# A change to a kernel

A Trainium2 kernel in raw Bass. Each change is traced through the code before it is run; then its result is given, and at the end why.

## The inputs

From the reference program:

~~~python
kernel_name = 'mk_gnn_resnorm_d1_gnn_r8_8547be'
_drawn_inputs = setup_inputs
def setup_inputs(seed: int=0):
    np.random.seed(seed)
    _w = jnp.asarray
    def _rec_inputs():
        import jax
        import jax.numpy as jnp
        _gk = jax.random.key(seed)
        x = -0.0001006 + 1 * jax.random.normal(jax.random.fold_in(_gk, 1), (12500, 96), jnp.float32)
        _s = jax.random.randint(jax.random.fold_in(_gk, 2), (200000,), 0, 12500, jnp.int32)
        _d = jax.random.randint(jax.random.fold_in(_gk, 3), (200000,), 0, 12500, jnp.int32)
        _loop = jnp.arange(12500, dtype=jnp.int32)
        src = jnp.concatenate([_s, _d, _loop])
        dst = jnp.concatenate([_d, _s, _loop])
        _o = jnp.argsort(dst, stable=True)
        src = src[_o]
        dst = dst[_o]
        edge_attr_96 = 5.93493e-05 + 1.00006 * jax.random.normal(jax.random.fold_in(_gk, 11), (412500, 96), jnp.float32)
        return (x, src, dst, edge_attr_96)
    x, src, dst, edge_attr_96 = _rec_inputs()
    def _L0_gnn_setup():
        import jax, jax.numpy as jnp
        import numpy as np
        N_NODES = 6250
        N_EDGES = 100000
        IN_DIM = 96
        NUM_HEADS = 8
        HEAD_DIM = IN_DIM // NUM_HEADS
        key = jax.random.key(seed)
        ks = jax.random.split(key, 11)
        s = 1.0 / np.sqrt(IN_DIM)
        return {'x': jax.random.normal(ks[0], (N_NODES, IN_DIM), dtype=jnp.float32), 'edge_index': jax.random.randint(ks[1], (2, N_EDGES), 0, N_NODES, dtype=jnp.int64), 'edge_attr': jax.random.normal(ks[2], (N_EDGES, IN_DIM), dtype=jnp.float32), 'Wq': jax.random.normal(ks[3], (IN_DIM, IN_DIM), dtype=jnp.float32) * s, 'bq': jax.random.normal(ks[4], (IN_DIM,), dtype=jnp.float32) * s, 'Wk': jax.random.normal(ks[5], (IN_DIM, IN_DIM), dtype=jnp.float32) * s, 'bk': jax.random.normal(ks[6], (IN_DIM,), dtype=jnp.float32) * s, 'We': jax.random.normal(ks[7], (IN_DIM, IN_DIM), dtype=jnp.float32) * s, 'be': jax.random.normal(ks[8], (IN_DIM,), dtype=jnp.float32) * s, 'Wv': jax.random.normal(ks[9], (IN_DIM, IN_DIM), dtype=jnp.float32) * s, 'bv': jax.random.normal(ks[10], (IN_DIM,), dtype=jnp.float32) * s}
    _L0_gnn_all = _L0_gnn_setup()
    _L0_gnn_in = {k: v for k, v in _L0_gnn_all.items() if k in ('Wq', 'bq', 'Wk', 'bk', 'We', 'be', 'Wv', 'bv')}
    del _L0_gnn_all
    return {'x': x, 'src': src, 'dst': dst, 'edge_attr_96': edge_attr_96, 'L0_gnn_Wq': _L0_gnn_in['Wq'], 'L0_gnn_bq': _L0_gnn_in['bq'], 'L0_gnn_Wk': _L0_gnn_in['Wk'], 'L0_gnn_bk': _L0_gnn_in['bk'], 'L0_gnn_We': _L0_gnn_in['We'], 'L0_gnn_be': _L0_gnn_in['be'], 'L0_gnn_Wv': _L0_gnn_in['Wv'], 'L0_gnn_bv': _L0_gnn_in['bv']}
def setup_inputs(seed=0):
    import zlib
    import numpy as np
    out = dict(_drawn_inputs(seed))
    spreads = {}
    factors = {}
    for name, (base, spread) in spreads.items():
        noise = np.random.default_rng([zlib.crc32(name.encode()), seed]).standard_normal(out[name].shape)
        drawn = base * np.exp(spread * noise) if base else spread * noise
        out[name] = jnp.asarray(drawn.astype(out[name].dtype))
    for name, factor in factors.items():
        out[name] = (out[name] * factor).astype(out[name].dtype)
    return out
~~~

## The kernel

This version passes the check below. Parts that the changes do not touch are left out, as marked.

~~~python
from contextlib import ExitStack
import concourse.bass as bass
from concourse import mybir
ALU = mybir.AluOpType
ACT = mybir.ActivationFunctionType
AX_X = mybir.AxisListType.X
F32 = mybir.dt.float32
BF16 = mybir.dt.bfloat16
I32 = mybir.dt.int32
I16 = mybir.dt.int16
P = 128
HEADS = 8
G = 4
CHUNK = P * G
WIN = 32
WIN_SHIFT = 5
PARTS = 3
SEL = WIN * PARTS
RING = 8
HALF = RING // 2
NP = 125
NP16 = 112
BATCH = 4
NOWHERE = -1.0e6
def at_least(engine, sem, value):
    if not (isinstance(value, int) and value <= 0):
        engine.wait_ge(sem, value)
def run_steps(engine, step, chunks, lag, round_values=None, from_round=0):
    rounds = (chunks - 1) // RING
    if from_round == 0:
        for s in range(RING):
            step(s, s, None)
    with engine.Fori(1, rounds) as i:
        values = [None] * RING if round_values is None else round_values(i)
        for u in range(RING):
            step(i * RING + u, u, values[u])
    for s in range(rounds * RING, chunks + lag):
        step(s, s % RING, None)
def run_batches(engine, step, batches, lag, shift=0, after_first=None, before_last=None):
    rounds = (batches - 1 - shift) // 4
    for b in range(4 + shift):
        step(b, b % 4)
    if after_first is not None:
        after_first()
    with engine.Fori(1, rounds) as i:
        for u in range(4):
            step(i * 4 + u + shift, (u + shift) % 4)
    if before_last is not None:
        before_last()
    for b in range(rounds * 4 + shift, batches + lag):
        step(b, b % 4)
def gnn_kernel(nc, x, src, dst, edge_attr, Wq, bq, Wk, bk, We, be, Wv, bv, out):
    N, D = x.shape
    E = src.shape[0]
    HD = D // HEADS
    DA = D + 1
    DZ = D + HEADS
    C = (E + CHUNK - 1) // CHUNK
    FULL = E // CHUNK
    DUP = C * CHUNK - E
    NQ = 115
    NJ = FULL // NQ
    TILES = N // NP
    N_PAD = (N + WIN + P - 1) // P * P
    QSCALE = float(HD) ** -0.5
    EPS_LN = 1e-5
    assert NQ * NJ == FULL and FULL == C - 1 and NP * TILES == N and DUP % G == 0
    BATCHES = TILES // BATCH
# ... lines 69 to 71 left out
    kv_dram = nc.dram_tensor("kv_table", (N, 2 * D), F32)
    q_dram = nc.dram_tensor("q_table", (N_PAD * PARTS, D), BF16)
    dst16_dram = nc.dram_tensor("dst_by_chunk", (C * CHUNK,), I16)
    base_dram = nc.dram_tensor("chunk_base", (C,), I32)
    extra_dram = nc.dram_tensor("chunk_extra_windows", (C,), I32)
    with ExitStack() as ctx:
        def sb(name, shape, dt=F32):
            return ctx.enter_context(nc.sbuf_tensor(name, shape, dt))
        def sem(name):
            return ctx.enter_context(nc.semaphore(name))
# ... lines 82 to 87 left out
        ident = sb("ident", [P, P])
        w_kvq = sb("w_kvq", [DA, 3 * D])
        w_e = sb("w_e", [DA, D])
# ... lines 91 to 113 left out
        ea = sb("ea", [P, RING, G, D])
# ... lines 115 to 118 left out
        eaT = sb("eaT", [DA, 2, CHUNK])
        away = sb("away", [SEL, CHUNK], BF16)
        ohT = sb("ohT", [SEL, 2, CHUNK], BF16)
        oh = sb("oh", [P, 2, G, WIN])
        kqe = sb("kqe", [P, G, D])
        raw_score = sb("raw_score", [P, G * HEADS])
        score = sb("score", [P, 2, G * HEADS])
        msg = sb("msg", [P, 2, G, DZ])
# ... lines 127 to 141 left out
        bank = [ctx.enter_context(nc.psum_tensor(f"bank{i}", [P, 512], F32)) for i in range(8)]
        eaT_ps, e_ps, q_ps, sum_ps = bank[0:2], bank[2:4], bank[4:6], bank[6:8]
        iota_made = sem("iota_made")
        ident_step = sem("ident_step")
# ... lines 146 to 173 left out
        node_id_ready = sem("node_id_ready")
        dst_turned = sem("dst_turned")
        rel_made = sem("rel_made")
        most_ready = sem("most_ready")
        acc_zeroed = sem("acc_zeroed")
        ea_in = [sem(f"ea_in{i}") for i in range(RING)]
        dst_b_in = [sem(f"dst_b_in{i}") for i in range(2)]
        q_win_in = [sem(f"q_win_in{i}") for i in range(RING)]
        src_idx_in = [sem(f"src_idx_in{i}") for i in range(2)]
        loads_allowed = sem("loads_allowed")
        slots_taken = sem("slots_taken")
        kv_in = [sem(f"kv_in{i}") for i in range(RING)]
        ea_turned = sem("ea_turned")
        eaT_copied = sem("eaT_copied")
        e_ready = sem("e_ready")
        away_done = sem("away_done")
        ohT_built = sem("ohT_built")
        q_ready = sem("q_ready")
        kq_done = sem("kq_done")
        kqe_done = sem("kqe_done")
        heads_summed = sem("heads_summed")
        score_ready = sem("score_ready")
        exp_done = sem("exp_done")
        oh_built = sem("oh_built")
        msg_ready = sem("msg_ready")
        sums_ready = sem("sums_ready")
        acc_added = sem("acc_added")
        f_ea_in = sem("f_ea_in")
        f_src_in = sem("f_src_in")
        f_dst_in = sem("f_dst_in")
        f_q_win_in = sem("f_q_win_in")
        f_kv_in = sem("f_kv_in")
        f_turned = sem("f_turned")
        f_eaT_copied = sem("f_eaT_copied")
        f_e_ready = sem("f_e_ready")
        f_id_set = sem("f_id_set")
        f_ohT_built = sem("f_ohT_built")
        f_q_added = sem("f_q_added")
# ... lines 212 to 244 left out
        NODE_PARTS = [(0, NP16), (NP16, NP)]
        def landed_half(engine, c, u):
            if isinstance(c, int):
                engine.wait_ge(dst_b_in[u // HALF], 16 * (c // RING + 1))
            else:
                engine.wait_ge(dst_b_in[u // HALF], (c - u) * (16 // RING) + 16)
        def landed(engine, sems, c, u, per_load):
            if isinstance(c, int):
                engine.wait_ge(sems[u], per_load * (c // RING + 1))
            else:
                engine.wait_ge(sems[u], (c - u) * (per_load // RING) + per_load)
        IN_TAB = "these tables hold a chunk's least destination and how many further windows it has"
        def load_bases(engine, first):
            return nc.values_load_multi_w_load_instructions(
                base_tab[0:1, bass.ds(first, RING)], engines=(engine.engine,), min_val=0, max_val=N - 1,
                skip_runtime_bounds_check_because=IN_TAB)[1]
        def taken(engine, sem, value=1):
            engine.wait_ge(sem, value)
            engine.sem_clear(sem)
        f_looked = sem("f_looked")
        def further_pass(engine, chunk, every=None):
            reach = engine.value_load(most[0:1, 0:1], min_val=0, max_val=N // WIN)
            with engine.If(reach > 0):
                with engine.Fori(0, C) as c:
                    if every is not None:
                        every(c)
                    extra = engine.value_load(extra_tab[0:1, bass.ds(c, 1)], min_val=0, max_val=N // WIN)
                    with engine.If(extra > 0):
                        chunk(c, extra)
                    engine.sem_inc(f_looked, 1)
        def wait_all(engine, sems):
            for u in range(4):
                engine.wait_ge(sems[u], 32 * ((BATCHES - u + 3) // 4))
        def wait_batch(engine, sems, b, u):
            engine.wait_ge(sems[u], 32 * (b // 4 + 1) if isinstance(b, int) else (b - u) * 8 + 32)
        def within(node):
            return nc.s_assert_within(node, 0, N - 1, skip_runtime_bounds_check_because=
                                      "a chunk's windows end with the one that holds its greatest destination")
        def load_x(engine, b, h):
            for lo, hi in NODE_PARTS:
                engine.dma_start(x_in[lo:hi, h, :, :], x_t[lo:hi, bass.ds(b * BATCH, BATCH), :]).then_inc(x_in_landed[h], 16)
        block = ctx.enter_context(nc.Block())
        @block.sync
        def _(sp):
            def load_sources(s, h):
                count = min(HALF, C - s) if isinstance(s, int) else HALF
                whole = count - 1 if isinstance(s, int) and s + count == C else count
                sp.dma_start(src_idx[:, h * HALF:h * HALF + whole, :], src[bass.ds(s * CHUNK, whole * CHUNK)].rearrange(
                    "(c p g) -> p c g", p=P, g=G)).then_inc(src_idx_in[h], 16)
                if whole < count:
                    sp.dma_start(src_idx[:, h * HALF + whole, :], src[E - CHUNK:E].rearrange(
                        "(p g) -> p g", g=G)).then_inc(src_idx_in[h], 16)
            def node_batch(b, u):
                sp.wait_ge(kv_evac, (b + 1) * 2)
                for lo, hi in NODE_PARTS:
                    sp.dma_start(kv_t[lo:hi, bass.ds(b * BATCH, BATCH), :], kv_out[lo:hi, u, :, :]).then_inc(kv_stored[u], 16)
# ... lines 301 to 307 left out
            def load_edges(s, u, first_edge):
                sp.dma_start(ea[:, u, :, :], edge_attr[bass.ds(first_edge, CHUNK), :].rearrange(
                    "(p g) d -> p g d", g=G)).then_inc(ea_in[u], 16)
            def load_queries(u, base):
                sp.dma_start(q_win[:, u, :], q_dram[bass.ds(base * PARTS, SEL), :]).then_inc(q_win_in[u], 16)
            def load_destinations(s, h):
                count = min(HALF, C - s) if isinstance(s, int) else HALF
                sp.dma_start(dst_b[:, h * HALF:h * HALF + count, :], dst16_dram[bass.ds(s * CHUNK, count * CHUNK)].rearrange(
                    "(a c r) -> a c r", a=1, c=count).to_broadcast((SEL, count, CHUNK))).then_inc(dst_b_in[h], 16)
            def step(s, u, base):
                first_edge = E - CHUNK if isinstance(s, int) and s == C - 1 else s * CHUNK
                if base is None:
                    base = sp.value_load(base_tab[0:1, bass.ds(s, 1)], min_val=0, max_val=N - 1)
                used = s - (HALF if u % HALF == 0 else RING - 1)
                at_least(sp, ea_turned, used)
                at_least(sp, kq_done, used)
                sp.sem_inc(loads_allowed, 1)
                if u % HALF == 0:
                    load_sources(s, u // HALF)
                    load_destinations(s, u // HALF)
                load_edges(s, u, first_edge)
                load_queries(u, base)
            for u in range(RING):
                load_edges(u, u, u * CHUNK)
            sp.wait_ge(dst16_stored, 32)
            for h in range(2):
                load_destinations(h * HALF, h)
            def store_queries(b, u):
                sp.wait_ge(q_parts_ready, b + 1)
                for lo, hi in NODE_PARTS:
                    sp.dma_start(q_t[lo:hi, bass.ds(b * BATCH, BATCH), :, :], q_out[lo:hi, u, :, :, :]).then_inc(q_stored[u], 16)
# ... lines 339 to 341 left out
            wait_all(sp, q_stored)
            first_bases = load_bases(sp, 0)
            for u in range(RING):
                load_queries(u, first_bases[u])
            run_steps(sp, step, C, 0, lambda i: load_bases(sp, i * RING), from_round=1)
            sp.wait_ge(most_ready, 1)
            def first_edge_of(c):
                return nc.s_assert_within(c * CHUNK - (c // (C - 1)) * DUP, 0, E - CHUNK,
                                          skip_runtime_bounds_check_because="c is below C")
            def gathered(c):
                sp.dma_start(src_idx[:, 0, :], src[bass.ds(first_edge_of(c), CHUNK)].rearrange(
                    "(p g) -> p g", g=G)).then_inc(f_src_in, 16)
                sp.wait_ge(f_kv_in, (c + 1) * (16 * G))
            def further(c, extra):
                base = sp.value_load(base_tab[0:1, bass.ds(c, 1)], min_val=0, max_val=N - 1)
                first_edge = first_edge_of(c)
                sp.dma_start(ea[:, 0, :, :], edge_attr[bass.ds(first_edge, CHUNK), :].rearrange(
                    "(p g) d -> p g d", g=G)).then_inc(f_ea_in, 16)
                sp.dma_start(dst_b[:, 0, :], dst16_dram[bass.ds(c * CHUNK, CHUNK)].rearrange(
                    "(a r) -> a r", a=1).to_broadcast((SEL, CHUNK))).then_inc(f_dst_in, 16)
                sp.dma_start(q_win[:, 0, :], q_dram[bass.ds(base * PARTS, SEL), :]).then_inc(f_q_win_in, 16)
                with sp.Fori(0, extra) as j:
                    taken(sp, f_load_go)
                    row = within(base + (j + 1) * WIN)
                    sp.dma_start(q_win[:, 0, :], q_dram[bass.ds(row * PARTS, SEL), :]).then_inc(f_q_win_in, 16)
                taken(sp, f_chunk_done)
            sp.wait_ge(acc_added, C)
            further_pass(sp, further, gathered)
            def load_res(b, u):
                for lo, hi in NODE_PARTS:
                    sp.dma_start(x_res[lo:hi, u, :, :], x_t[lo:hi, bass.ds(b * BATCH, BATCH), :]).then_inc(x_res_in[u], 16)
            def output(b, u):
                if not isinstance(b, int) or b + 1 < BATCHES:
                    at_least(sp, res_added, b - 2)
                    load_res(b + 1, (u + 1) % 4)
                if not isinstance(b, int) or b >= 2:
                    v = (u - 2) % 4
                    sp.wait_ge(y_ready, b - 1)
                    for lo, hi in NODE_PARTS:
                        sp.dma_start(out_t[lo:hi, bass.ds((b - 2) * BATCH, BATCH), :], y[lo:hi, v, :, :]).then_inc(y_stored[v], 16)
# ... lines 382 to 386 left out
        def _(pool):
# ... lines 388 to 398 left out
            pool.wait_ge(ones_ready, 2)
            nc.gpsimd.memset(eaT[D:DA, :, :], 1.0).then_inc(ones_ready, 1)
            pool.wait_ge(ones_ready, 3)
            nc.gpsimd.memset(accT[:, N:N_PAD], 0.0).then_inc(acc_zeroed, 1)
# ... lines 403 to 422 left out
            wait_all(pool, kv_stored)
            def step(s, u, _):
                at_least(pool, msg_ready, s - RING + 1)
                if u % HALF == 0:
                    if isinstance(s, int):
                        pool.wait_ge(src_idx_in[u // HALF], 16 * (s // RING + 1 + (s + HALF >= C)))
                    else:
                        pool.wait_ge(src_idx_in[u // HALF], (s - u) * (16 // RING) + 16)
                pool.sem_inc(slots_taken, 1)
                for g in range(G):
                    pool.indirect_dma_start(kv[:, u, g, :], None, kv_dram[:, :],
                                            bass.IndirectOffsetOnAxis(ap=src_idx[:, u, g:g + 1], axis=0)
                                            ).then_inc(kv_in[u], 16)
            run_steps(pool, step, C, 0)
            def gather(c):
                taken(pool, f_src_in, 16)
                for g in range(G):
                    pool.indirect_dma_start(kv[:, 0, g, :], None, kv_dram[:, :],
                                            bass.IndirectOffsetOnAxis(ap=src_idx[:, 0, g:g + 1], axis=0)
                                            ).then_inc(f_kv_in, 16)
            def further(c, extra):
                pool.sem_inc(f_looked, 1)
# ... lines 445 to 447 left out
        def _(pe):
            pe.wait_ge(ident_ready, 1)
            def node_batch(b, u):
                h = u % 2
                if not isinstance(b, int) or b < BATCHES:
                    wait_batch(pe, x_in_landed, b, u)
                    at_least(pe, x_copied, b - 1)
                    for j in range(BATCH):
                        last = nc.tensor.transpose(bank[h][0:D, j * NP:(j + 1) * NP], x_in[0:NP, u, j, :],
                                                   ident[0:NP, 0:NP])
                    last.then_inc(x_turned, 1)
                if not isinstance(b, int) or b >= 1:
                    if isinstance(b, int) and b == 1:
                        pe.wait_ge(ones_ready, 1)
# ... lines 462 to 465 left out
                    pe.wait_ge(x_copied, b)
                    at_least(pe, kv_evac, (m - 1) * 2)
                    for j in range(BATCH):
                        out_ps = bank[2 + 2 * (1 - h) + j // 2][0:NP, j % 2 * 2 * D:(j % 2 + 1) * 2 * D]
                        last = nc.tensor.matmul(out_ps, xT[:, (m * BATCH + j) * NP:(m * BATCH + j + 1) * NP], w_kvq[:, 0:2 * D],
                                                start=True, stop=True)
                        if j % 2 == 1:
                            last.then_inc(kv_done, 1)
            def turn_destinations():
                pe.wait_ge(dst_float, 1)
                for j in range(NJ):
                    at_least(pe, rel_made, j - 1)
                    rows = dst_nat[:, j * CHUNK:(j + 1) * CHUNK].rearrange("q (p g) -> q g p", g=G)
                    for g in range(G):
                        last = nc.tensor.transpose(bank[6 + j % 2][:, g * NQ:(g + 1) * NQ], rows[:, g, :], ident[0:NQ, 0:NQ])
                    last.then_inc(dst_turned, 1)
            for b in range(BATCHES + 1):
                node_batch(b, b % 4)
                if b == 4:
                    turn_destinations()
            def query_batch(b, u):
                at_least(pe, q_first_off, b - 3)
                for j in range(BATCH):
                    last = nc.tensor.matmul(bank[2 + u][0:NP, j * D:(j + 1) * D], xT[:, (b * BATCH + j) * NP:(b * BATCH + j + 1) * NP],
                                            w_kvq[:, 2 * D:3 * D], start=True, stop=True)
                last.then_inc(q_done, 1)
            pe.wait_ge(w_q_scaled, 1)
            pe.wait_ge(kv_evac, 2 * BATCHES)
            for b in range(BATCHES):
                query_batch(b, b % 4)
            pe.wait_ge(q_first_off, BATCHES)
            pe.wait_ge(rel_made, NJ + 1)
            pe.wait_ge(w_e_in, 32)
            pe.wait_ge(ones_ready, 3)
            def step(s, u, _):
                c, v = s - 1, (u - 1) % RING
                turning = not isinstance(s, int) or s < C
                projecting = not isinstance(s, int) or 0 <= c < C
                if turning:
                    landed(pe, ea_in, s, u, 16)
                if projecting:
                    pe.wait_ge(eaT_copied, c + 1)
                    at_least(pe, kqe_done, c - 1)
                for g in range(G):
                    if turning:
                        turned = nc.tensor.transpose(eaT_ps[u % 2][0:D, g * P:(g + 1) * P], ea[:, u, g, :], ident[:, :])
                    if projecting:
                        projected = nc.tensor.matmul(e_ps[v % 2][:, g * D:(g + 1) * D], eaT[:, v % 2, g * P:(g + 1) * P],
                                                     w_e[:, :], start=True, stop=True)
                if turning:
                    turned.then_inc(ea_turned, 1)
                if projecting:
                    projected.then_inc(e_ready, 1)
                    pe.wait_ge(ohT_built, c + 1)
                    landed(pe, q_win_in, c, v, 16)
                    sel = ohT[:, v % 2, :].rearrange("n (p g) -> n g p", g=G)
                    for g in range(G):
                        last = nc.tensor.matmul(q_ps[v % 2][:, g * D:(g + 1) * D], sel[:, g, :], q_win[:, v, :],
                                                start=(g == 0), stop=(g == G - 1), skip_group_check=True)
                    last.then_inc(q_ready, 1)
                c, v = s - 3, (u - 3) % RING
                if not isinstance(s, int) or 0 <= c < C:
                    pe.wait_ge(msg_ready, c + 1)
                    pe.wait_ge(oh_built, c + 1)
                    at_least(pe, acc_added, c - 1)
                    for g in range(G):
                        last = nc.tensor.matmul(sum_ps[v % 2][0:DZ, 0:WIN], msg[:, v % 2, g, :], oh[:, v % 2, g, :],
                                                start=(g == 0), stop=(g == G - 1))
                    last.then_inc(sums_ready, 1)
            run_steps(pe, step, C, 3)
            def further(c, extra):
                sel = f_ohT[:, :].rearrange("n (p g) -> n g p", g=G)
                def add_queries(first):
                    taken(pe, f_ohT_built)
                    taken(pe, f_q_win_in, 16)
                    for g in range(G):
                        last = nc.tensor.matmul(q_ps[0][:, g * D:(g + 1) * D], sel[:, g, :], q_win[:, 0, :],
                                                start=first and g == 0, stop=(g == G - 1), skip_group_check=True)
                    last.then_inc(f_q_added, 1)
                taken(pe, f_ea_in, 16)
                for g in range(G):
                    last = nc.tensor.transpose(eaT_ps[0][0:D, g * P:(g + 1) * P], ea[:, 0, g, :], ident[:, :])
                last.then_inc(f_turned, 1)
                taken(pe, f_eaT_copied)
                for g in range(G):
                    last = nc.tensor.matmul(e_ps[0][:, g * D:(g + 1) * D], eaT[:, 0, g * P:(g + 1) * P], w_e[:, :],
                                            start=True, stop=True)
                last.then_inc(f_e_ready, 1)
                add_queries(True)
                with pe.Fori(0, extra) as j:
                    add_queries(False)
                taken(pe, f_msg_ready)
                with pe.Fori(0, extra) as j:
                    taken(pe, f_oh_built)
                    for g in range(G):
                        last = nc.tensor.matmul(sum_ps[0][0:DZ, 0:WIN], msg[:, 0, g, :], f_oh[:, g, :],
                                                start=(g == 0), stop=(g == G - 1))
                    last.then_inc(f_sums_ready, 1)
                    taken(pe, f_acc_added)
                pe.sem_inc(f_chunk_done, 1)
                pe.sem_inc(f_chunk_done_act, 1)
            pe.wait_ge(most_ready, 1)
            further_pass(pe, further)
            def turn_back(b, u):
                h = u % 2
                pe.wait_ge(accP_copied, b + 1)
                at_least(pe, y_attended, b - 1)
                for j in range(BATCH):
                    last = nc.tensor.transpose(bank[h][0:NP, j * DZ:(j + 1) * DZ], accP[:, h, j, :], ident[0:DZ, 0:DZ])
                last.then_inc(acc_turned, 1)
            run_batches(pe, turn_back, BATCHES, 0)
        @block.scalar
        def _(act):
# ... lines 579 to 586 left out
            act.dma_start(dst_end[:, :], dst[E - CHUNK:E].rearrange("(p g) -> p g", g=G)).then_inc(ends_in, 16)
            act.dma_start(w_e[0:D, :], We[:, :]).then_inc(w_e_in, 16)
            act.dma_start(w_e[D:DA, :], be.rearrange("(a d) -> a d", a=1)).then_inc(w_e_in, 16)
            def node_batch(b, u):
                h = u % 2
                if not isinstance(b, int) or b < BATCHES:
                    act.wait_ge(x_turned, b + 1)
                    if not isinstance(b, int) or b + 4 < BATCHES:
                        load_x(act, b + 4, u)
                    nc.scalar.copy(xT[0:D, bass.ds(b * (BATCH * NP), BATCH * NP)], bank[h][0:D, 0:BATCH * NP]).then_inc(x_copied, 1)
                if not isinstance(b, int) or b >= 1:
                    m, um = b - 1, (u - 1) % 4
                    if not isinstance(b, int) or m >= 4:
                        wait_batch(act, kv_stored, m - 4, um)
                    for k in range(2):
                        act.wait_ge(kv_done, m * 2 + k + 1)
                        nc.scalar.copy(kv_out[0:NP, um, 2 * k:2 * k + 2, :],
                                       bank[2 + 2 * (1 - h) + k][0:NP, 0:4 * D].rearrange("p (j d) -> p j d", d=2 * D)).then_inc(kv_evac, 1)
            run_batches(act, node_batch, BATCHES, 1, 1)
            def query_batch(b, u):
                if not isinstance(b, int) or b < BATCHES:
                    act.wait_ge(q_done, b + 1)
                    if not isinstance(b, int) or b >= 4:
                        wait_batch(act, q_stored, b - 4, u)
                    nc.scalar.copy(q_out[0:NP, u, :, 0, :], bank[2 + u][0:NP, 0:BATCH * D].rearrange(
                        "p (j d) -> p j d", d=D)).then_inc(q_first, 1)
                if not isinstance(b, int) or b >= 1:
                    act.wait_ge(q_first_off, b)
                    nc.scalar.copy(q_out[0:NP, (u - 1) % 4, :, 1, :], q_rest[0:NP, (u - 1) % 2, :, :]).then_inc(q_second, 1)
            run_batches(act, query_batch, BATCHES, 1, 1)
            act.wait_ge(node_id_ready, 1)
            def step(s, u, _):
                if not isinstance(s, int) or s < C:
                    act.wait_ge(ea_turned, s + 1)
                    at_least(act, e_ready, s - 1)
                    nc.scalar.copy(eaT[0:D, u % 2, :], eaT_ps[u % 2][0:D, :]).then_inc(eaT_copied, 1)
                    if u % HALF == 0:
                        landed_half(act, s, u)
                    at_least(act, ohT_built, s)
                    nc.scalar.activation(away[:, :], dst_b[:, u, :], ACT.Abs,
                                         bias=minus_id[:, bass.ds(s, 1)]).then_inc(away_done, 1)
                    act.wait_ge(away_done, s + 1)
                    at_least(act, q_ready, s - 1)
                    nc.scalar.activation(ohT[:, u % 2, :], away[:, :], ACT.Relu, bias=1.0, scale=-1.0).then_inc(ohT_built, 1)
                c, v = s - 2, (u - 2) % RING
                if not isinstance(s, int) or 0 <= c < C:
                    act.wait_ge(score_ready, c + 1)
                    at_least(act, acc_added, c - 1)
                    nc.scalar.activation(msg[:, v % 2, :, D:DZ],
                                         score[:, v % 2, :].rearrange("p (g h) -> p g h", g=G), ACT.Exp).then_inc(exp_done, 1)
            run_steps(act, step, C, 2)
            def further(c, extra):
                taken(act, f_turned)
                nc.scalar.copy(eaT[0:D, 0, :], eaT_ps[0][0:D, :]).then_inc(f_eaT_copied, 1)
                taken(act, f_score_ready)
                nc.scalar.activation(msg[:, 0, :, D:DZ], score[:, 0, :].rearrange("p (g h) -> p g h", g=G),
                                     ACT.Exp).then_inc(f_exp_done, 1)
                taken(act, f_chunk_done_act)
            act.wait_ge(most_ready, 1)
            further_pass(act, further)
            acc_cols = accT[0:DZ, 0:N].rearrange("f (p t) -> f t p", t=TILES)
            act.wait_ge(acc_added, C)
            def collect(b, h):
                at_least(act, acc_turned, b - 1)
                nc.scalar.copy(accP[:, h, :, :], acc_cols[:, bass.ds(b * BATCH, BATCH), :]).then_inc(accP_copied, 1)
            def output(b, u):
                if not isinstance(b, int) or b + 1 < BATCHES:
                    collect(b + 1, (u + 1) % 2)
                if not isinstance(b, int) or b >= 2:
                    v = (u - 2) % 4
                    act.wait_ge(coef_ready, b - 1)
                    for j in range(BATCH):
                        last = nc.scalar.activation(y[0:NP, v, j, :], y[0:NP, v, j, :], ACT.Identity,
                                                    scale=std_inv[0:NP, v % 2, j:j + 1], bias=shift[0:NP, v % 2, j:j + 1])
                    last.then_inc(y_ready, 1)
                if not isinstance(b, int) or 1 <= b <= BATCHES:
                    v = (u - 1) % 4
                    act.wait_ge(var_ready, b)
                    at_least(act, std_inverted, b - 2)
                    nc.scalar.activation(std[0:NP, v % 2, :], var[0:NP, v % 2, :], ACT.Sqrt).then_inc(rooted, 1)
                if not isinstance(b, int) or b < BATCHES:
                    act.wait_ge(mean_ready, b + 1)
                    at_least(act, sq_summed, b - 1)
                    for j in range(BATCH):
                        last = nc.scalar.activation(ysq[0:NP, u % 2, j, :], y[0:NP, u, j, :], ACT.Square,
                                                    bias=minus_mean[0:NP, u, j:j + 1])
                    last.then_inc(squared, 1)
            collect(0, 0)
            run_batches(act, output, BATCHES, 2)
        @block.vector
        def _(dve):
# ... lines 678 to 682 left out
            nc.vector.tensor_copy(sel_row[:, :], sel_row_i[:, :]).then_inc(ident_step, 1)
            nc.vector.tensor_tensor(ident[:, :], iota[:, :], part[:, 0:1].to_broadcast((P, P)), ALU.is_equal).then_inc(ident_ready, 1)
            dve.wait_ge(w_kvq_in, 16 * 6)
            nc.vector.tensor_scalar(w_kvq[:, 2 * D:3 * D], w_kvq[:, 2 * D:3 * D], QSCALE, None, ALU.mult).then_inc(w_q_scaled, 1)
# ... lines 687 to 720 left out
            def query_batch(b, u):
                if not isinstance(b, int) or b < BATCHES:
                    dve.wait_ge(q_first, b + 1)
                    at_least(dve, q_parts_ready, b - 1)
                    nc.vector.tensor_tensor(q_rest[0:NP, u % 2, :, :], bank[2 + u][0:NP, 0:BATCH * D].rearrange("p (j d) -> p j d", d=D),
                                            q_out[0:NP, u, :, 0, :], ALU.subtract).then_inc(q_first_off, 1)
                    nc.vector.memset(accT[:, b * BATCH * NP:(b + 1) * BATCH * NP], 0.0).then_inc(acc_zeroed, 1)
                if not isinstance(b, int) or b >= 1:
                    dve.wait_ge(q_second, b)
                    nc.vector.tensor_tensor(q_out[0:NP, (u - 1) % 4, :, 2, :], q_rest[0:NP, (u - 1) % 2, :, :],
                                            q_out[0:NP, (u - 1) % 4, :, 1, :], ALU.subtract).then_inc(q_parts_ready, 1)
            for b in range(BATCHES + 1):
                query_batch(b, b % 4)
            dve.wait_ge(acc_zeroed, 1 + BATCHES)
            def step(s, u, base):
                a, m, n = s - 2, s - 3, s - 4
                ua, um, un = (u - 2) % RING, (u - 3) % RING, (u - 4) % RING
                scores = not isinstance(s, int) or 0 <= a < C
                messages = not isinstance(s, int) or 0 <= m < C
                sums = not isinstance(s, int) or 0 <= n < C
                if scores:
                    dve.wait_ge(q_ready, a + 1)
                    landed(dve, kv_in, a, ua, 16 * G)
                    at_least(dve, heads_summed, a)
                    nc.vector.tensor_tensor(kqe[:, :, :], kv[:, ua, :, 0:D],
                                            q_ps[ua % 2][:, 0:G * D].rearrange("p (g d) -> p g d", g=G), ALU.mult).then_inc(kq_done, 1)
                if messages:
                    at_least(dve, sums_ready, m - 1)
                    nc.vector.tensor_tensor(oh[:, um % 2, :, :], iota[:, 0:WIN].unsqueeze(1).to_broadcast((P, G, WIN)),
                                            rel[:, bass.ds(m * G, G)].unsqueeze(2).to_broadcast((P, G, WIN)),
                                            ALU.is_equal).then_inc(oh_built, 1)
                if scores:
                    dve.wait_ge(kq_done, a + 1)
                    dve.wait_ge(e_ready, a + 1)
                    nc.vector.tensor_tensor(kqe[:, :, :], kqe[:, :, :],
                                            e_ps[ua % 2][:, 0:G * D].rearrange("p (g d) -> p g d", g=G), ALU.mult).then_inc(kqe_done, 1)
                if messages:
                    dve.wait_ge(exp_done, m + 1)
                    nc.vector.tensor_tensor(msg[:, um % 2, :, 0:D].rearrange("p g (h d) -> p g h d", d=HD),
                                            kv[:, um, :, D:2 * D].rearrange("p g (h d) -> p g h d", d=HD),
                                            msg[:, um % 2, :, D:DZ].unsqueeze(3).to_broadcast((P, G, HEADS, HD)),
                                            ALU.mult).then_inc(msg_ready, 1)
                if scores:
                    dve.wait_ge(kqe_done, a + 1)
                    at_least(dve, score_ready, a)
                    nc.vector.tensor_reduce(raw_score[:, :], kqe[:, :, :].rearrange("p g (h d) -> p (g h) d", d=HD),
                                            AX_X, ALU.add).then_inc(heads_summed, 1)
                if sums:
                    if base is None:
                        base = dve.value_load(base_tab[0:1, bass.ds(n, 1)], min_val=0, max_val=N - 1)
                    dve.wait_ge(sums_ready, n + 1)
                    at_least(dve, acc_added, n)
                    acc = accT[0:DZ, bass.ds(base, WIN)]
                    nc.vector.tensor_tensor(acc, sum_ps[un % 2][0:DZ, 0:WIN], acc, ALU.add).then_inc(acc_added, 1)
                if scores:
                    dve.wait_ge(heads_summed, a + 1)
                    at_least(dve, exp_done, a - 1)
                    nc.vector.tensor_scalar(score[:, ua % 2, :], raw_score[:, :], -5.0, 5.0, ALU.max, ALU.min).then_inc(score_ready, 1)
            run_steps(dve, step, C, 4, lambda i: load_bases(dve, i * RING - 4))
            def further(c, extra):
                base = dve.value_load(base_tab[0:1, bass.ds(c, 1)], min_val=0, max_val=N - 1)
                def find_queries():
                    taken(dve, f_id_set)
                    nc.vector.tensor_tensor(f_ohT[:, :], dst_b[:, 0, :], f_node_id[:, 0:1].to_broadcast((SEL, CHUNK)),
                                            ALU.is_equal).then_inc(f_ohT_built, 1)
                    taken(dve, f_q_added)
                nc.vector.tensor_scalar(f_node_id[:, :], minus_id[:, bass.ds(c, 1)], -1.0, None, ALU.mult).then_inc(f_id_set, 1)
                taken(dve, f_dst_in, 16)
                find_queries()
                with dve.Fori(0, extra) as j:
                    dve.sem_inc(f_load_go, 1)
                    nc.vector.tensor_scalar(f_node_id[:, :], f_node_id[:, :], float(WIN), None, ALU.add).then_inc(f_id_set, 1)
                    find_queries()
                dve.wait_ge(f_kv_in, (c + 1) * (16 * G))
                nc.vector.tensor_tensor(kqe[:, :, :], kv[:, 0, :, 0:D],
                                        q_ps[0][:, 0:G * D].rearrange("p (g d) -> p g d", g=G), ALU.mult).then_inc(f_kq_done, 1)
                taken(dve, f_kq_done)
                taken(dve, f_e_ready)
                nc.vector.tensor_tensor(kqe[:, :, :], kqe[:, :, :],
                                        e_ps[0][:, 0:G * D].rearrange("p (g d) -> p g d", g=G), ALU.mult).then_inc(f_kqe_done, 1)
                taken(dve, f_kqe_done)
                nc.vector.tensor_reduce(raw_score[:, :], kqe[:, :, :].rearrange("p g (h d) -> p (g h) d", d=HD),
                                        AX_X, ALU.add).then_inc(f_heads_summed, 1)
                taken(dve, f_heads_summed)
                nc.vector.tensor_scalar(score[:, 0, :], raw_score[:, :], -5.0, 5.0, ALU.max, ALU.min).then_inc(f_score_ready, 1)
                taken(dve, f_exp_done)
                nc.vector.tensor_tensor(msg[:, 0, :, 0:D].rearrange("p g (h d) -> p g h d", d=HD),
                                        kv[:, 0, :, D:2 * D].rearrange("p g (h d) -> p g h d", d=HD),
                                        msg[:, 0, :, D:DZ].unsqueeze(3).to_broadcast((P, G, HEADS, HD)),
                                        ALU.mult).then_inc(f_msg_ready, 1)
                nc.vector.tensor_copy(f_rel[:, :], rel[:, bass.ds(c * G, G)]).then_inc(f_rel_set, 1)
                taken(dve, f_rel_set)
                with dve.Fori(0, extra) as j:
                    nc.vector.tensor_scalar(f_rel[:, :], f_rel[:, :], float(-WIN), None, ALU.add).then_inc(f_rel_set, 1)
                    taken(dve, f_rel_set)
                    nc.vector.tensor_tensor(f_oh[:, :, :], iota[:, 0:WIN].unsqueeze(1).to_broadcast((P, G, WIN)),
                                            f_rel[:, :].unsqueeze(2).to_broadcast((P, G, WIN)),
                                            ALU.is_equal).then_inc(f_oh_built, 1)
                    taken(dve, f_sums_ready)
                    acc = accT[0:DZ, bass.ds(within(base + (j + 1) * WIN), WIN)]
                    nc.vector.tensor_tensor(acc, sum_ps[0][0:DZ, 0:WIN], acc, ALU.add).then_inc(f_acc_added, 1)
            further_pass(dve, further)
            def output(b, u):
                h, v, w = u % 2, (u - 1) % 4, (u - 2) % 4
                first = not isinstance(b, int) or b < BATCHES
                second = not isinstance(b, int) or 1 <= b <= BATCHES
                third = not isinstance(b, int) or b >= 2
                sums = bank[h][0:NP, 0:BATCH * DZ].rearrange("p (j f) -> p j f", f=DZ)
                zi, yb = z_inv[0:NP, h, :, :], y[0:NP, u, :, :]
                if first:
                    dve.wait_ge(acc_turned, b + 1)
                    nc.vector.tensor_scalar(zi, sums[:, :, D:DZ], 1e-6, None, ALU.add).then_inc(z_step, 1)
                if third:
                    dve.wait_ge(rooted, b - 1)
# ... lines 835 to 869 left out
_INS = ['x', 'src', 'dst', 'edge_attr_96', 'L0_gnn_Wq', 'L0_gnn_bq', 'L0_gnn_Wk', 'L0_gnn_bk',
        'L0_gnn_We', 'L0_gnn_be', 'L0_gnn_Wv', 'L0_gnn_bv']
def kernel(**inputs):
# ... lines 873 to 878 left out
    for name in _INS:
        a = _np.ascontiguousarray(inputs[name])
        arrays[f"in_{name}_dram"] = a
        args.append(nc.dram_tensor(f"in_{name}_dram", a.shape, _mybir.dt.from_np(a.dtype), kind="ExternalInput").ap())
    args.append(nc.dram_tensor("out_0_dram", inputs["x"].shape, _mybir.dt.float32, kind="ExternalOutput").ap())
# ... lines 884 to 887 left out
~~~

## The check

Each version is built for the chip and then run in the instruction-level simulator with its race detector on. The run must end, and the outputs must be finite and agree with the reference within bounds. A version can fail by a data race, a semaphore race, a deadlock, NaN or inf, wrong values, a read of memory that it has not written, or a refusal by the build. The simulator fills memory that was never written with NaN and refuses most reads of bytes that still belong to an earlier tile.

## Change 1, to the kernel above

~~~diff
--- before.py
+++ after.py
@@ -15,6 +15,8 @@
 WIN = 32
 WIN_SHIFT = 5
 PARTS = 3
+PROJ_LAG = 2
+SUM_LAG = 5
 SEL = WIN * PARTS
 RING = 8
 HALF = RING // 2
@@ -183,12 +185,10 @@
         loads_allowed = sem("loads_allowed")
         slots_taken = sem("slots_taken")
         kv_in = [sem(f"kv_in{i}") for i in range(RING)]
-        ea_turned = sem("ea_turned")
+        pe_step = sem("pe_step")
         eaT_copied = sem("eaT_copied")
-        e_ready = sem("e_ready")
         away_done = sem("away_done")
         ohT_built = sem("ohT_built")
-        q_ready = sem("q_ready")
         kq_done = sem("kq_done")
         kqe_done = sem("kqe_done")
         heads_summed = sem("heads_summed")
@@ -196,7 +196,6 @@
         exp_done = sem("exp_done")
         oh_built = sem("oh_built")
         msg_ready = sem("msg_ready")
-        sums_ready = sem("sums_ready")
         acc_added = sem("acc_added")
         f_ea_in = sem("f_ea_in")
         f_src_in = sem("f_src_in")
@@ -319,7 +318,7 @@
                 if base is None:
                     base = sp.value_load(base_tab[0:1, bass.ds(s, 1)], min_val=0, max_val=N - 1)
                 used = s - (HALF if u % HALF == 0 else RING - 1)
-                at_least(sp, ea_turned, used)
+                at_least(sp, pe_step, used)
                 at_least(sp, kq_done, used)
                 sp.sem_inc(loads_allowed, 1)
                 if u % HALF == 0:
@@ -498,9 +497,11 @@
             pe.wait_ge(w_e_in, 32)
             pe.wait_ge(ones_ready, 3)
             def step(s, u, _):
-                c, v = s - 1, (u - 1) % RING
+                c, v = s - PROJ_LAG, (u - PROJ_LAG) % RING
+                n, w = s - SUM_LAG, (u - SUM_LAG) % RING
                 turning = not isinstance(s, int) or s < C
                 projecting = not isinstance(s, int) or 0 <= c < C
+                summing = not isinstance(s, int) or 0 <= n < C
                 if turning:
                     landed(pe, ea_in, s, u, 16)
                 if projecting:
@@ -508,31 +509,26 @@
                     at_least(pe, kqe_done, c - 1)
                 for g in range(G):
                     if turning:
-                        turned = nc.tensor.transpose(eaT_ps[u % 2][0:D, g * P:(g + 1) * P], ea[:, u, g, :], ident[:, :])
+                        last = nc.tensor.transpose(eaT_ps[u % 2][0:D, g * P:(g + 1) * P], ea[:, u, g, :], ident[:, :])
                     if projecting:
-                        projected = nc.tensor.matmul(e_ps[v % 2][:, g * D:(g + 1) * D], eaT[:, v % 2, g * P:(g + 1) * P],
-                                                     w_e[:, :], start=True, stop=True)
-                if turning:
-                    turned.then_inc(ea_turned, 1)
+                        nc.tensor.matmul(e_ps[v % 2][:, g * D:(g + 1) * D], eaT[:, v % 2, g * P:(g + 1) * P],
+                                         w_e[:, :], start=True, stop=True)
                 if projecting:
-                    projected.then_inc(e_ready, 1)
                     pe.wait_ge(ohT_built, c + 1)
                     landed(pe, q_win_in, c, v, 16)
                     sel = ohT[:, v % 2, :].rearrange("n (p g) -> n g p", g=G)
                     for g in range(G):
                         last = nc.tensor.matmul(q_ps[v % 2][:, g * D:(g + 1) * D], sel[:, g, :], q_win[:, v, :],
                                                 start=(g == 0), stop=(g == G - 1), skip_group_check=True)
-                    last.then_inc(q_ready, 1)
-                c, v = s - 3, (u - 3) % RING
-                if not isinstance(s, int) or 0 <= c < C:
-                    pe.wait_ge(msg_ready, c + 1)
-                    pe.wait_ge(oh_built, c + 1)
-                    at_least(pe, acc_added, c - 1)
+                if summing:
+                    pe.wait_ge(msg_ready, n + 1)
+                    pe.wait_ge(oh_built, n + 1)
+                    at_least(pe, acc_added, n - 1)
                     for g in range(G):
-                        last = nc.tensor.matmul(sum_ps[v % 2][0:DZ, 0:WIN], msg[:, v % 2, g, :], oh[:, v % 2, g, :],
+                        last = nc.tensor.matmul(sum_ps[w % 2][0:DZ, 0:WIN], msg[:, w % 2, g, :], oh[:, w % 2, g, :],
                                                 start=(g == 0), stop=(g == G - 1))
-                    last.then_inc(sums_ready, 1)
-            run_steps(pe, step, C, 3)
+                last.then_inc(pe_step, 1)
+            run_steps(pe, step, C, SUM_LAG)
             def further(c, extra):
                 sel = f_ohT[:, :].rearrange("n (p g) -> n g p", g=G)
                 def add_queries(first):
@@ -617,8 +613,7 @@
             act.wait_ge(node_id_ready, 1)
             def step(s, u, _):
                 if not isinstance(s, int) or s < C:
-                    act.wait_ge(ea_turned, s + 1)
-                    at_least(act, e_ready, s - 1)
+                    act.wait_ge(pe_step, s + 1)
                     nc.scalar.copy(eaT[0:D, u % 2, :], eaT_ps[u % 2][0:D, :]).then_inc(eaT_copied, 1)
                     if u % HALF == 0:
                         landed_half(act, s, u)
@@ -626,7 +621,6 @@
                     nc.scalar.activation(away[:, :], dst_b[:, u, :], ACT.Abs,
                                          bias=minus_id[:, bass.ds(s, 1)]).then_inc(away_done, 1)
                     act.wait_ge(away_done, s + 1)
-                    at_least(act, q_ready, s - 1)
                     nc.scalar.activation(ohT[:, u % 2, :], away[:, :], ACT.Relu, bias=1.0, scale=-1.0).then_inc(ohT_built, 1)
                 c, v = s - 2, (u - 2) % RING
                 if not isinstance(s, int) or 0 <= c < C:
@@ -733,25 +727,23 @@
                 query_batch(b, b % 4)
             dve.wait_ge(acc_zeroed, 1 + BATCHES)
             def step(s, u, base):
-                a, m, n = s - 2, s - 3, s - 4
-                ua, um, un = (u - 2) % RING, (u - 3) % RING, (u - 4) % RING
+                a, m, n = s, s - 1, s - 3
+                ua, um, un = u, (u - 1) % RING, (u - 3) % RING
                 scores = not isinstance(s, int) or 0 <= a < C
                 messages = not isinstance(s, int) or 0 <= m < C
                 sums = not isinstance(s, int) or 0 <= n < C
+                dve.wait_ge(pe_step, a + PROJ_LAG + 1)
                 if scores:
-                    dve.wait_ge(q_ready, a + 1)
                     landed(dve, kv_in, a, ua, 16 * G)
                     at_least(dve, heads_summed, a)
                     nc.vector.tensor_tensor(kqe[:, :, :], kv[:, ua, :, 0:D],
                                             q_ps[ua % 2][:, 0:G * D].rearrange("p (g d) -> p g d", g=G), ALU.mult).then_inc(kq_done, 1)
                 if messages:
-                    at_least(dve, sums_ready, m - 1)
                     nc.vector.tensor_tensor(oh[:, um % 2, :, :], iota[:, 0:WIN].unsqueeze(1).to_broadcast((P, G, WIN)),
                                             rel[:, bass.ds(m * G, G)].unsqueeze(2).to_broadcast((P, G, WIN)),
                                             ALU.is_equal).then_inc(oh_built, 1)
                 if scores:
                     dve.wait_ge(kq_done, a + 1)
-                    dve.wait_ge(e_ready, a + 1)
                     nc.vector.tensor_tensor(kqe[:, :, :], kqe[:, :, :],
                                             e_ps[ua % 2][:, 0:G * D].rearrange("p (g d) -> p g d", g=G), ALU.mult).then_inc(kqe_done, 1)
                 if messages:
@@ -768,7 +760,6 @@
                 if sums:
                     if base is None:
                         base = dve.value_load(base_tab[0:1, bass.ds(n, 1)], min_val=0, max_val=N - 1)
-                    dve.wait_ge(sums_ready, n + 1)
                     at_least(dve, acc_added, n)
                     acc = accT[0:DZ, bass.ds(base, WIN)]
                     nc.vector.tensor_tensor(acc, sum_ps[un % 2][0:DZ, 0:WIN], acc, ALU.add).then_inc(acc_added, 1)
@@ -776,7 +767,7 @@
                     dve.wait_ge(heads_summed, a + 1)
                     at_least(dve, exp_done, a - 1)
                     nc.vector.tensor_scalar(score[:, ua % 2, :], raw_score[:, :], -5.0, 5.0, ALU.max, ALU.min).then_inc(score_ready, 1)
-            run_steps(dve, step, C, 4, lambda i: load_bases(dve, i * RING - 4))
+            run_steps(dve, step, C, 3, lambda i: load_bases(dve, i * RING - 3))
             def further(c, extra):
                 base = dve.value_load(base_tab[0:1, bass.ds(c, 1)], min_val=0, max_val=N - 1)
                 def find_queries():
~~~

### Trace

1. The hunks, in order.
- Constants: `PROJ_LAG = 2`, `SUM_LAG = 5` are added.
- Semaphores: `ea_turned` becomes `pe_step`; `e_ready`, `q_ready`, `sums_ready` are removed.
- SP step: it waits on `pe_step` in place of `ea_turned`, guarding the ring slots `ea`, `q_win`, `dst_b`, `src_idx`.
- PE step head: projection chunk `c = s - 2`, sum chunk `n = s - 5`.
- PE step body: one `last.then_inc(pe_step, 1)` ends each step; the lag is 5. It touches `eaT_ps` (banks 0-1), `e_ps` (2-3), `q_ps` (4-5), `sum_ps` (6-7).
- ACT step: the `eaT` copy waits on `pe_step >= s + 1`; the waits on `e_ready` and `q_ready` go. The Exp block keeps `c = s - 2`.
- DVE step: `a, m, n = s, s - 1, s - 3`, one wait `pe_step >= a + 3` at the top; the waits on `q_ready`, `e_ready` and both on `sums_ready` go; lag 3, bases from `i * RING - 3`.

2. Counts. E = 412500 and CHUNK = 512 give FULL = 805, C = 806, matching NQ·NJ = 115·7. PE runs s = 0..810. Steps below 806 turn, steps 2..807 project, steps 5..810 sum, so every step defines `last` and `pe_step` ends at 811. DVE runs s = 0..808, and its last wait is `pe_step >= 811`, which is the final count. In steps 2..4 and 806..807 `last` is the final `q_ps` matmul, issued after the unnamed `e_ps` matmuls. The Trainium skill, "TensorE: Matmul & The Clock Gate", states that matmuls start and end in program order and that a transpose is a matmul, so `pe_step >= s + 1` means all of step s has completed.

3. What each engine needs, from the printed waits.
- PE step s: `eaT_copied >= s - 1` and `ohT_built >= s - 1` (ACT step s-2), `kqe_done >= s - 3` (DVE step s-4), `msg_ready >= s - 4` and `oh_built >= s - 4` (chunk s-5, DVE step s-4), `acc_added >= s - 6` (chunk s-7, DVE step s-4).
- ACT step s: `pe_step >= s + 1`; for Exp of chunk s-2, `score_ready >= s - 1` (DVE step s-2) and `acc_added >= s - 3` (chunk s-4, added in DVE step s-1).
- DVE step s: `pe_step >= s + 3` (PE step s+2); `exp_done >= s` (chunk s-1, made at the end of ACT step s+1).

4. Does the chain through `exp_done` and `acc_added` close on itself? In the DVE step the order of the code is: kq multiply, `oh`, kqe multiply, then `dve.wait_ge(exp_done, m + 1)` before the `msg` multiply, then the reduce, then the `sums` block with `.then_inc(acc_added, 1)`. ACT has `at_least(act, acc_added, c - 1)` ahead of the Exp for chunk c. DVE step s waits for the Exp of chunk c = s-1, which needs `acc_added >= s - 2`, that is chunks 0..s-3 added. Chunk s-3 is the `n` of DVE step s itself, and its add stands after the wait.

By hand:
- DVE step 1: m = 0, needs `exp_done >= 1`. ACT step 2, c = 0: `score_ready >= 1` comes from DVE step 0, the `acc_added` value -1 is skipped by `at_least`. It proceeds.
- DVE step 2: m = 1, ACT step 3, c = 1: value 0, skipped; `score_ready >= 2` comes from DVE step 1. It proceeds.
- DVE step 3: m = 2, needs `exp_done >= 3`. ACT step 4, c = 2: `score_ready >= 3` is met, then `acc_added >= 1`. `sums` was false for steps 0..2 (n < 0), so `acc_added` is 0. Its first increment is the add of n = 0, later in DVE step 3, on the sequencer that is stopped at the `exp_done` wait.

The only increment of `acc_added` in the printed lines is that add; the `further` pass uses `f_acc_added`. DVE waits for ACT and ACT waits for DVE on every schedule.

5. The passing code must not show this cycle, which checks the arithmetic. There m = s-3 and n = s-4: the Exp of chunk s-3 needs `acc_added >= s - 4`, chunk s-5, added in step s-1. The distance m - n was 1 and is now 2, which moves the needed add into the waiting step.

6. Where do the others stop? DVE step 3 needs PE step 5, which needs ACT step 3 and `msg_ready >= 1`, `oh_built >= 1` from DVE step 1; all are available. PE step 6 needs ACT step 4's `eaT_copied >= 5` and `ohT_built >= 5`, both issued before the stuck wait, and `msg_ready >= 2`; it completes. PE step 7 needs `eaT_copied >= 6` from ACT step 5 and stops, with `pe_step` at 7. SP step 8 needs `pe_step >= 4` and `kq_done >= 4`; DVE step 3 issues its kq multiply before the stall, so SP goes on until step 12, where `kq_done >= 8` is never met. In the chunk loops everything before the stall lies in PE steps 0..6, ACT steps 0..4, DVE steps 0..3, SP steps up to 11 and Pool steps 0..9, so any earlier fault in these loops must be found there.

7. `eaT_ps`: does a transpose overwrite a bank that ACT is still reading? PE step s writes `eaT_ps[u % 2]`, last read by ACT for chunk s-2. `pe.wait_ge(eaT_copied, c + 1)` with c = s-2 stands before the loop. Step 2 waits for `eaT_copied >= 1` and then rewrites bank 0, which covers it exactly.

8. `eaT` and `ohT` without the removed ACT waits. ACT step s writes `eaT[:, u % 2]` and `ohT[:, u % 2]`, last read for chunk s-2 in PE step s. `act.wait_ge(pe_step, s + 1)` covers that whole step, and the Relu comes later on the same sequencer. The next PE reader of that half is step s+2, behind `eaT_copied` and `ohT_built`.

9. `e_ps`, `q_ps`: PE step s writes chunk s-2 into the banks of chunk s-4. `at_least(pe, kqe_done, c - 1)` is `s - 3`, the kqe multiply of chunk s-4, which itself waited on `kq_done`. Step 4 waits for `kqe_done >= 1` before rewriting banks 2 and 4. DVE reads chunk a after `pe_step >= a + 3`, the step that wrote it.

10. `oh`, `msg`, `sum_ps`. DVE step s writes `oh` and `msg[..., 0:D]` of chunk s-1 over chunk s-3, summed in PE step s+2, which the top wait covers; the same step wrote the `sum_ps` bank that the add reads. ACT's Exp into `msg` of chunk c stays behind `acc_added >= c - 1`, the very wait that blocks. Before the stall only chunks 0 and 1 are written, in separate halves.

11. SP reloads. Step 8 (`used` = 4) rewrites `ea` slot 0, `q_win` slot 0 and `dst_b`, `src_idx` slots 0..3. `kq_done >= 4` implies `pe_step >= 6`, hence `ohT_built >= 4` for the `dst_b` readers and landed gathers for chunks 0..3. Step 9 has `used` = 2 for slot 1, met by chunk 1's kq multiply. No unordered access results.

12. Uses of the removed names in the parts left out (kernel, node_batch, output) cannot be seen and are not assumed.

13. Weighing. No race or illegal operand appears in the steps that run before the stall. The cycle between `dve.wait_ge(exp_done, m + 1)` in DVE step 3 and `at_least(act, acc_added, c - 1)` in ACT step 4 is certain on every schedule. The forecast is a deadlock at chunk 2.

Verdict before the run: it deadlocks (chance of passing: 2 in 100).

### Result

The version deadlocked.

~~~text
DeadlockException: Deadlock detected!
simulate(): machine quiescent with 10 timeline(s) still parked — deadlock:
  Core 0: DVE waits for ACT, ACT waits for DVE.
  The program has branches, so an instruction said to be still to come may never run.
  Core 0: DVE is stuck at I-3601 (TensorTensor, kernel.py:751): exp_done (Sem182) is 2 and must be >= 3. ACT I-2894 (Activation, kernel.py:629) would add 1, but ACT is stuck at it; 19 more instructions would add to it.
  Core 0: ACT is stuck at I-2894 (Activation, kernel.py:629): acc_added (Sem185) is 0 and must be >= 1. DVE I-3614 (TensorTensor, kernel.py:765) would add 1, but comes 7 instructions after I-3601, where DVE is stuck; 21 more instructions would add to it.
  Core 0: PL is stuck at I-1101 (EventSemaphore, just before kernel.py:432): msg_ready (Sem184) is 2 and must be >= 3. DVE I-3601 (TensorTensor, kernel.py:751) would add 1, but DVE is stuck at it; 19 more instructions would add to it.
  Core 0: SP is stuck at I-446 (EventSemaphore, just before kernel.py:291): pe_step (Sem174) is 7 and must be >= 8. PE I-1925 (Matmult, kernel.py:528) would add 1, but comes 18 instructions after I-1904,
~~~

## Trying a fix

Step 4 found it: `exp_done` 2 of 3 is DVE step 3, `acc_added` 0 of 1 is ACT step 4. The Exp only needs `msg` of chunk c-2 free, which PE step c+3 provides, so `pe_step >= c + 4` suffices without the later add.

~~~diff
--- before.py
+++ after.py
@@ -626,5 +626,5 @@
                 if not isinstance(s, int) or 0 <= c < C:
                     act.wait_ge(score_ready, c + 1)
-                    at_least(act, acc_added, c - 1)
+                    act.wait_ge(pe_step, c + SUM_LAG - 1)
                     nc.scalar.activation(msg[:, v % 2, :, D:DZ],
                                          score[:, v % 2, :].rearrange("p (g h) -> p g h", g=G), ACT.Exp).then_inc(exp_done, 1)
~~~

PE step c+3 needs ACT step c+1, the msg multiply of chunk c-2 and the add of chunk c-4, all before the blocked Exp, so the cycle opens. Its completion also orders both readers of the old `msg` half. The last Exp asks for 809 of 811 steps. The remaining risk is a reuse beyond the old stall; the slot distances and the drain steps recount cleanly. Chance of passing: 91 in 100.

The patched version passed the check.

The run confirms that the cycle is gone and that no second fault hid behind it; the patched version was not run on a chip. The patch cures the fault and keeps both lags and the single PE count. ACT step s now waits for PE step s+1 before its Exp. From step 4 on that is the step whose sum matmuls read the old `msg` half; in steps 2 and 3 there is no old half to protect. Moving DVE's `sums` block ahead of the `exp_done` wait would also open the cycle; that was not run.

## Why change 1 failed

A wait cannot be met by an increment queued behind it on an engine that the wait holds up. The rule comes from the code, and the message bears it out. Before the change the needed add stood one DVE step earlier, so the same two waits were harmless.

A chip would hang too (not run): the cycle holds on every schedule, and the Trainium skill, "Debugging Trainium Hangs", names unsatisfiable semaphore waits as a cause of hangs.

The trace in hindsight. Step 4 decided it, with the right cause and values. Step 2 is false in one point: in steps 806..807 `summing` holds (n = 801, 802), so `last` is the final `sum_ps` matmul, not the final `q_ps` matmul; its counts and its conclusion about `pe_step` stand. The last sentence of step 10 holds for `msg` and `sum_ps` but not for `oh`: DVE step 3 writes `oh` of chunk 2 over chunk 0's half before the `exp_done` wait, ordered by `pe_step >= 6`. Neither slip touches the verdict.

The message confirms step 6's count of `pe_step` at 7. It shows SP held on `pe_step >= 8`, the first wait of its step 12 (`used` = 8); step 6 named the same step but the second wait, `kq_done >= 8`, which is also unmet with `kq_done` at 4.

No race was reported before the stall, and the patched version passed with the slot reuses of steps 7 to 11 run over all chunks, in line with those steps. Step 12 concerned left-out lines and assumed nothing; the build accepted the kernel and the patched version ran to its end, which settles that doubt. The trace named no second fault, and none showed.

To carry over. When a change alters the lags of one engine's pipeline step in raw Bass, recount every wait left unchanged, on every engine, and find the step and the position in that step of the increment it needs. An increment that lands after a wait depending on it, on the same engine, closes a cycle.
